# A change to a kernel

A Trainium2 kernel in raw Bass. Each change is traced through the code before it is run; then its result is given, and at the end why.

## The inputs

From the reference program:

~~~python
kernel_name = 'mk_gps_d1_gnn_r8_9501a9'
~~~

The reference program's inputs, by name, type and shape:

~~~text
x: float32 [6250, 256]
src: int32 [100000]
dst: int32 [100000]
edge_weight: float32 [100000]
L0_gnn_W: float32 [4, 256, 64]
L0_gnn_a_self: float32 [4, 64]
L0_gnn_a_neigh: float32 [4, 64]
L0_gnn_bias: float32 [4, 64]
L0_mix_w_qkv: float32 [256, 1536]
L0_mix_w_out: float32 [512, 256]
L0_mix_b_out: float32 [256]
L0_ffn_gate_w: float32 [256, 16]
L0_ffn_gate_b: float32 [16]
L0_ffn_w1: float32 [16, 256, 512]
L0_ffn_b1: float32 [16, 512]
L0_ffn_w2: float32 [16, 512, 256]
L0_ffn_b2: float32 [16, 256]
L0_ffn_gamma: float32 [256]
L0_ffn_beta: float32 [256]
~~~

## The kernel

This version passes the check below. Parts that the changes do not touch are left out, as marked.

~~~python
import math
from contextlib import ExitStack
import concourse.bass as bass
from concourse import mybir
P = 128
ALU = mybir.AluOpType
ACT = mybir.ActivationFunctionType
AX = mybir.AxisListType.X
F32 = mybir.dt.float32
I32 = mybir.dt.int32
U32 = mybir.dt.uint32
BF16 = mybir.dt.bfloat16
EPS = 1e-5
ds = bass.ds
# ... lines 15 to 17 left out
    def enter(self, turn, per, first=0):
        self.base, self.local, self.turn, self.per = self.base + self.local - first * per, 0, turn, per
        self.first = first
# ... lines 21 to 37 left out
FAR = 2.0 ** 100
FAR = 2.0 ** 100
def nodes_and_sort(nc, ctx, a, m):
    N, D = a["x"].shape
    H, _, FO = a["W"].shape
    HF = H * FO
# ... lines 44 to 50 left out
    FEAT = HF + 2 * H
    X, ident = m["X"], m["ident"]
    E = a["src"].shape[0]
# ... lines 54 to 59 left out
    def sb(name, shape, dt=F32):
        return ctx.enter_context(nc.sbuf_tensor(name, shape, dt))
# ... lines 62 to 82 left out
    attn = inside(6 * width + PAIRS * P, 2, HF)
    assert PAIRS * P + 2 * HF + 512 <= 2 * width
# ... lines 85 to 89 left out
    wtmp = sb("wtmp", [P, HF])
# ... lines 91 to 102 left out
    feat_sb = sb("feat_sb", [P, 2, HF + H])
# ... lines 104 to 110 left out
    mask = inside(6 * width + PAIRS * P + 2 * HF, 512)
# ... lines 112 to 163 left out
    early, slots, at, spare = [], [[] for _ in range(NT)], 0, EARLY
# ... lines 165 to 168 left out
    for i in range(NT):
        spare = min(spare + SLOT - (STATS if i % GT == 2 and i // GT + 1 < GROUPS else 0.0), 2 * SLOT)
        while at < len(plan) and cost[plan[at][0]] <= spare:
            if plan[at][0] == "turn" and slots[i]:
                break
            slots[i].append(plan[at])
# ... lines 175 to 193 left out
    with nc.Block() as block:
        @block.sync
        def _(sp):
            sp.wait_ge(e_zero, 4)
            done = WHOLE * P
            rows, over = (E - done) // P, (E - done) % P
            for name, t in (("src", srcb), ("dst", dstb), ("ew", wgt[:, 0, :])):
                sp.dma_start(t[:, 0:WHOLE], a[name][0:done].rearrange("(p f) -> p f", f=WHOLE)).then_inc(e_in, 16)
                sp.dma_start(t[0:rows, WHOLE:WIDE], a[name][done:done + rows * P].rearrange("(p f) -> p f", f=P)).then_inc(e_in, 16)
                sp.dma_start(t[rows:rows + 1, WHOLE:WHOLE + over],
                             a[name][done + rows * P:E].rearrange("(u f) -> u f", u=1)).then_inc(e_in, 16)
# ... lines 205 to 239 left out
            def chain(ins):
                split.step(ins)
                pool.wait_ge(split.sem, split.value())
# ... lines 243 to 248 left out
        def copy_weights(act, entry):
            kind, k, arg, buf, late, without, n = entry
            if kind == "swap":
                cols = slice(0, live(k, arg >= 7))
# ... lines 253 to 256 left out
                nc.scalar.activation(wgt[:, 1 - buf, cols], wgt[:, buf, cols], ACT.Copy).then_inc(w_copied, 1)
        def weights_back(act, entry, during):
# ... lines 259 to 262 left out
            if during:
                act.wait_ge(w_turned, 2 * n["turn"] + 1)
                nc.scalar.activation(to[:, 0:512], p_s[:], ACT.Copy).then_inc(w_back, 1)
                act.wait_ge(w_turned, 2 * n["turn"] + 2)
                if arg:
                    width = live(k, True) - 512
                    nc.scalar.activation(to[:, 512:512 + width], p_s[:, 0:width], ACT.Copy).then_inc(w_back, 1)
                else:
                    ins = nc.scalar.activation(to[:, 512:WHOLE], p_s[:, 0:256], ACT.Copy)
                    if not without:
                        ins = nc.scalar.activation(to[0:LATE, WHOLE:WIDE], p_s[0:LATE, 256:384], ACT.Copy)
                    ins.then_inc(w_back, 1)
            else:
                act.wait_ge(w_turned, 2 * n["turn"] + 2)
                width = live(k, True) if arg else WHOLE
                ins = nc.scalar.activation(to[:, 0:width], p_vv[:, 0:width], ACT.Copy)
                if not arg and not without:
                    ins = nc.scalar.activation(to[0:LATE, WHOLE:WIDE], p_vv[0:LATE, WHOLE:WIDE], ACT.Copy)
                ins.then_inc(w_back, 2)
        @block.scalar
        def _(act):
            act.dma_start(wqkv[:], a["wqkv"].rearrange("(b p) n -> p b n", p=P)).then_inc(w_in, 16)
            for h in range(H):
                act.dma_start(wgat[:, :, h * FO:(h + 1) * FO],
                              a["W"][h].rearrange("(b p) o -> p b o", p=P)).then_inc(w_in, 16)
            act.dma_start(attn[:, 1, :], a["a_self"].rearrange("(u h) o -> u (h o)", u=1).to_broadcast([P, HF])).then_inc(w_in, 16)
            act.dma_start(attn[:, 0, :], a["a_neigh"].rearrange("(u h) o -> u (h o)", u=1).to_broadcast([P, HF])).then_inc(w_in, 16)
            act.dma_start(wout[:], a["w_out"].rearrange("(g p) n -> p g n", p=P)).then_inc(w_in, 16)
            act.dma_start(bout[:], a["b_out"].rearrange("(u n) -> u n", u=1)).then_inc(w_in, 16)
            def spread(g):
                t = slice(tiles_of(g)[0], tiles_of(g)[-1] + 1)
# ... lines 294 to 298 left out
            for g in range(PAIRS):
                act.wait_ge(wq_turned, g + 1)
                nc.scalar.activation(wqT[:, g, :], p_first[g % 2][:, 0:D], ACT.Copy).then_inc(wqT_copied, 1)
            def copy_t(i):
# ... lines 303 to 306 left out
                nc.scalar.activation(xnT_s[:, i % 2, :, :], p_t[:, 0:D].rearrange("p (b n) -> p b n", b=KB),
                                     ACT.Copy).then_inc(t_copied, 1)
            def stage(i):
# ... lines 310 to 312 left out
                nc.scalar.activation(table[:, i, :], p_f[:, HF + H:FEAT], ACT.Copy)
                nc.scalar.activation(feat_sb[:, i % 2, :], p_f[:, 0:HF + H], ACT.Copy).then_inc(f_staged, 1)
            def squares_of(i):
# ... lines 316 to 319 left out
                nc.scalar.activation(k_sb[:, i % KB3, :], p_k[par], ACT.Copy).then_inc(k_copied, 1)
# ... lines 321 to 324 left out
            def roots(i):
# ... lines 326 to 328 left out
                nc.scalar.activation(std[:, i % 2, :], var[:, i % 2, :], ACT.Sqrt, bias=eps[:, 0:1],
                                     scale=1.0 / 64).then_inc(std_made, 1)
            spread(0)
            copy_t(0)
            for i in range(NT):
# ... lines 334 to 336 left out
                for at, entry in enumerate(slots[i]):
# ... lines 338 to 341 left out
                if not slots[i] and i:
# ... lines 343 to 347 left out
            for g in range(PAIRS):
                act.wait_ge(t_done, g + 1)
                nc.scalar.activation(t_sb[:, g, :], p_v[g % 2][:, 0:D], ACT.Copy).then_inc(tt_copied, 1)
            act.wait_ge(g_done, 1)
            for b in range(KB):
                nc.scalar.activation(G[:, b, :], p_k[b][:, 0:D], ACT.Copy, scale=1.0 / N).then_inc(g_copied, 1)
# ... lines 354 to 357 left out
        def _(dve):
            def chain(ins):
                link.step(ins)
                dve.wait_ge(link.sem, link.value())
# ... lines 362 to 376 left out
            def weights_prepared():
                dve.wait_ge(w_in, 16 * (5 + H))
                for b in range(KB):
# ... lines 380 to 382 left out
                    chain(nc.vector.tensor_tensor(kv, kv, wmean[:].unsqueeze(2).to_broadcast([P, 2 * MH, 64]), ALU.subtract))
                for b in range(KB):
                    for s in range(2):
                        w = wgat[:, b, 0:HF]
                        chain(nc.vector.tensor_tensor(wtmp[:], w, attn[:, s, :], ALU.mult))
                        chain(nc.vector.tensor_reduce(wgat[:, b, HF + s * H:HF + (s + 1) * H],
                                                      wtmp[:].rearrange("p (h o) -> p h o", o=FO), AX, ALU.add))
                dve.sem_inc(weights_done, 1)
            def take_stats(g):
                tiles = tiles_of(g)
                t = slice(tiles[0], tiles[-1] + 1)
# ... lines 394 to 408 left out
            def invert(g):
                t = slice(tiles_of(g)[0], tiles_of(g)[-1] + 1)
# ... lines 411 to 439 left out
            def sign(entry):
                kind, k, _, buf, late, without, n = entry
                after(n)
                cols = key[:, buf, :]
                if k == 1:
                    parts = [halves(cols, 1)[0]]
                elif k < 7:
                    v = cols.rearrange("p (g b a c) -> p g b a c", b=2, a=2, c=1 << (k - 1))
                    parts = [v[:, :, 0, 1, :], v[:, :, 1, 0, :]]
                elif k == 7:
                    parts = [halves(cols, 6)[0]]
                elif k == 15:
                    parts = [cols[:, 128:384], cols[:, 640:WHOLE]]
                elif k == 16:
                    parts = [cols[:, 256:WHOLE]]
                elif k == LOG:
                    parts = [cols[:, 0:512]]
                else:
                    width = LIVE if k < 11 else WHOLE
                    v = cols[:, 0:width].rearrange("p (g b a c) -> p g b a c", b=2, a=2, c=1 << (k - 8))
                    parts = [v[:, :, 0, 1, :], v[:, :, 1, 0, :]]
                    if k == 11:
                        parts.append(cols[:, WHOLE:WHOLE + LATE // 2])
                for part in parts:
                    ins = nc.vector.tensor_scalar(part, part, -1.0, None, ALU.mult)
                if k == 7:
                    ins.then_inc(half_signed, 1)
                    dve.wait_ge(half_signed, 1)
                    ins = nc.vector.tensor_scalar(cols, cols, parity[:, 0:1], None, ALU.mult)
                ins.then_inc(signed, 1)
                dve.wait_ge(signed, n["sign"] + 1)
            def swap(entry):
# ... lines 472 to 477 left out
                if turned and bit == 9:
                    both = [(slice(0, LIVE - 512), slice(512, LIVE), slice(0, LIVE - 512))]
                    kept = slice(LIVE - 512, 512)
                elif turned and bit == 8:
                    both = [(slice(0, 256), slice(256, 512), slice(0, 256)),
                            (slice(512, 512 + LATE), slice(WHOLE, LIVE), slice(256, 256 + LATE))]
                    kept = slice(512 + LATE, WHOLE)
                else:
                    whole = WHOLE if turned and k >= 16 and bit >= 4 else width
                    both, kept = [], slice(whole, LIVE) if whole < width else None
# ... lines 488 to 504 left out
                if whole:
                    ins = nc.vector.copy_predicated(
                        paired(w2[:, 0:whole], bit),
                        mk.bitcast(U32).unsqueeze(2).to_broadcast([P, whole >> (bit + 1), 2, 1 << bit]),
# ... lines 509 to 525 left out
            def scale_v(i):
# ... lines 527 to 532 left out
                nc.vector.tensor_tensor(v_sb[:, i % KB3, :].rearrange("p (h o) -> p h o", o=64),
                                        p_v[par].rearrange("p (h o) -> p h o", o=64),
                                        rkv[:, par, :].unsqueeze(2).to_broadcast([P, MH, 64]), ALU.mult).then_inc(v_scaled, 1)
# ... lines 536 to 540 left out
            for i in range(NT):
                if i % GT == 4 and i // GT + 1 < GROUPS:
                    invert(i // GT + 1)
                for entry in slots[i][0:1]:
# ... lines 545 to 547 left out
                for entry in slots[i][1:2]:
# ... lines 549 to 551 left out
                for entry in slots[i][2:]:
# ... lines 553 to 558 left out
            for half in range(2):
                r = slice(half * 64, half * 64 + 64)
# ... lines 561 to 567 left out
        def _(pe):
# ... lines 569 to 640 left out
            def dots(i):
                pe.wait_ge(k_copied, i + 1)
                pe.wait_ge(v_scaled, i + 1)
                for g in range(PAIRS):
                    cols = slice(g * P, (g + 1) * P)
                    last = nc.tensor.matmul(p_dots[:, g, :], v_sb[:, i % KB3, cols], k_sb[:, i % KB3, cols],
# ... lines 647 to 649 left out
            for i in range(NT):
                project(i, [entry for entry in slots[i] if entry[0] == "turn"])
# ... lines 652 to 698 left out
SB = 32
HB = SB // 2
RB = 2
def edge_stream(nc, ctx, a, m):
    N = a["x"].shape[0]
    H, FO = a["a_self"].shape
    HF = H * FO
    NT = -(-N // P)
    NSB = m["NSB"]
    TURNS = NSB // RB
    RING = 4
    HS = H * SB
    GP = 8
    LANES = HB * P
    NCH = -(-a["src"].shape[0] // P)
    Q = -(-(NCH + 1) // P)
    CH, PAIRS = Q * P, m["PAIRS"]
    QJ, half, LOW = -(-PAIRS // P), PAIRS // 2, (1 << 13) - 1
    assert NT <= 1 << TILE_BITS and PACK * TILE_BITS <= 24 and QJ <= Q and NCH < CH <= 1024 and half <= 512
    assert NSB % RB == 0 and SB % RING == 0 and SB % PACK == 0 and HS == P
    acc, ident = m["acc"], m["ident"]
    pair_rel, pair_w, pair_idx = m["pair_rel"], m["pair_w"], m["pair_idx"]
    def sb(name, shape, dt=F32):
        return ctx.enter_context(nc.sbuf_tensor(name, shape, dt))
    def ps(name, shape, dt=F32):
        return ctx.enter_context(nc.psum_tensor(name, shape, dt))
    def sem(name):
        return m["sems"].enter_context(nc.semaphore(name))
    def split(t):
        return t.rearrange("p (b n) -> p b n", b=2)
    rows = m["rows_in"]
    idx = sb("idx_a", [P, 2 * RB, HB], I32)
    onehot, spread = m["onehot"], m["spread"]
    hot_t = sb("hot_t", [P, LANES], BF16)
# ... lines 733 to 739 stand in the diff
    from_first = sb("from_first", [HS, P])
    from_last = sb("from_last", [HS, P])
    max_f, max_b, top = sb("max_f", [HS, P]), sb("max_b", [HS, P]), sb("seg_top", [HS, P])
    arg = sb("arg", [HS, P])
    carry_col = sb("carry_col", [HS, 2])
    pens = sb("pens", [1, 2, H, SB + 1])
    edge_max = sb("edge_max", [1, 2 * H, SB + 1])
    run_f = sb("run_f", [1, H * (SB + 1)])
# ... lines 748 to 758 stand in the diff
    at, half_p = 4 * CH, P // 2
    srcB = big[:, at:at + CH].rearrange("p (q l) -> p q l", l=P)
    dstB = big[:, at + CH:at + 2 * CH].rearrange("p (q l) -> p q l", l=P)
    at += 2 * CH
    passes = big[:, at:at + Q * half].bitcast(BF16).rearrange("p (q n) -> p q n", q=Q)
    pick = big[:, at:at + Q * PAIRS].rearrange("p (q n) -> p q n", q=Q)
    rel = big[:, at + Q * PAIRS:at + (Q + 1) * PAIRS]
    at += (Q + 1) * PAIRS
    turned = big[:, at:at + QJ * half_p].bitcast(BF16).rearrange("p (q l) -> p q l", l=P)
    at += QJ * half_p
    word = big[0:1, at:at + PAIRS // PACK]
    assert at + PAIRS // PACK <= NT * (HF + H)
    line = onehot.rearrange("p g s l -> p (g s l)")
    iota_f, tile_f = line[:, 0:CH], line[:, CH:CH + PAIRS]
    chunk_f = hot_t[:].bitcast(F32)[:, 0:PAIRS]
    one, joined = spare_k[0:1, 0:PAIRS], spare_w[0:1, 0:PAIRS + 1]
    both = [keys[0:1, 0:PAIRS], iota_f[0:1, 0:PAIRS]]
    last = big[0:1, 4 * CH:4 * CH + PAIRS]
    place_f, step_f, step_i = sb("place_f", [P, Q]), sb("step_f", [P, Q]), sb("step_i", [P, Q], I32)
    ahead, ones_b = sb("ahead", [P, Q]), sb("ones_b", [P, P], BF16)
    zero = sb("zero_col", [P, 1])
    prep_made, passes_made, chunk_done, chunk_copied = sem("prep_made"), sem("passes_made"), sem("chunk_done"), sem("chunk_copied")
    pick_ready, codes_ready, pair_done, pair_copied = sem("pick_ready"), sem("codes_ready"), sem("pair_done"), sem("pair_copied")
    rel_ready, rel_flipped, flip_copied, last_rel_done = sem("rel_ready"), sem("rel_flipped"), sem("flip_copied"), sem("last_rel_done")
    rel_stored, links_made, zeroed = sem("rel_stored"), sem("links_made"), sem("zeroed")
    lane_made = sem("lane_made")
    idx_filled, gathered = sem("idx_filled"), [sem(f"rows{i}") for i in range(RB)]
# ... lines 786 to 789 left out
    carry_made, drop_made, col_turned, arg_made, arg_turned, ex_made = (
        sem("carry_made"), sem("drop_made"), sem("col_turned"), sem("arg_made"), sem("arg_turned"), sem("ex_made"))
    hot_made, scaled, faded, summed, added, started = (
        sem("hot_made"), sem("scaled"), sem("faded"), sem("summed"), sem("added"), sem("acc_started"))
# ... lines 794 to 804 left out
    def tiles_of(eng_type, word, count):
        _, words = nc.values_load_multi_w_load_instructions(
            m["pair_tiles"][0:1, ds(word, count)], engines=(eng_type,),
            min_val=0, max_val=(1 << (PACK * TILE_BITS)) - 1,
            skip_runtime_bounds_check_because="PACK tiles of TILE_BITS bits each")
# ... lines 810 to 816 left out
    with nc.Block() as block:
        @block.sync
        def _(sp):
            def spread_out(j):
                wait_turn(sp, hot_t_made, j)
                sp.dma_start(spread[:], m["code_d"][ds(j * LANES, LANES)].rearrange("(u l) -> u l", u=1)
                             .to_broadcast([P, LANES])).then_inc(spread_in, 16)
            def rel_out(k):
                wait_turn(sp, rel_copied, 2 * k)
                for h in range(H):
                    sp.dma_start(rel_rows[h * SB:(h + 1) * SB, :],
                                 m["code_d"][ds(k * (2 * LANES), 2 * LANES)].rearrange("(s l) -> s l", l=P)).then_inc(rel_in, 16)
            sp.wait_ge(flip_copied, 2)
# ... lines 830 to 853 left out
        def _(pool):
# ... lines 855 to 857 left out
                           allow_small_or_imprecise_dtypes=True).then_inc(prep_made, 1)
            nc.gpsimd.memset(ones_b[:], 1.0).then_inc(prep_made, 1)
            nc.gpsimd.memset(zero[:], 0.0).then_inc(prep_made, 1)
            nc.gpsimd.iota(lane[:], pattern=[[1, P]], base=0, channel_multiplier=0,
                           allow_small_or_imprecise_dtypes=True).then_inc(lane_made, 1)
            nc.gpsimd.iota(place[:], pattern=[[0, 1]], base=0, channel_multiplier=1,
                           allow_small_or_imprecise_dtypes=True).then_inc(lane_made, 1)
            with pool.Fori(0, TURNS) as turn:
                for part in range(2 * RB):
                    wait_apart(pool, idx_filled, 2 * RB * turn + (part + 1), passed)
                    b, lo = part // 2, part % 2 * HB
                    for s in range(HB):
                        nc.gpsimd.indirect_dma_start(
                            out=rows[:, b, lo + s, :], out_offset=None, in_=m["feat_d"],
                            in_offset=bass.IndirectOffsetOnAxis(idx[:, part, s:s + 1].bitcast(U32), 0)).then_inc(gathered[b], 16)
        @block.scalar
        def _(act):
            def fill(j, part):
                wait_turn(act, summed, (j - 2 * RB + 1) * HB + RING, RING + 1)
                nc.scalar.activation(idx[:, part, :], pair_idx[:, ds(j * HB, HB)], ACT.Copy).then_inc(idx_filled, 1)
            def head(k):
                act.wait_ge(rel_in, 16 * H * (k + 1))
                wait_turn(act, head_ready, k)
                nc.scalar.activation(far_rel[:], rel_rows[:], ACT.Copy, scale=FAR).then_inc(rel_copied, 1)
                act.wait_ge(rel_copied, 2 * k + 1)
                wait_turn(act, arg_made, k)
                nc.scalar.activation(from_first[:], rel_rows[:], ACT.Identity, bias=far_rel[:, 0:1],
                                     scale=-FAR).then_inc(rel_copied, 1)
# ... lines 886 to 901 stand in the diff
                act.wait_ge(chunk_done, 1)
                nc.scalar.activation(chunk_f[:, b * half:(b + 1) * half], wide[0][:, b * 512:b * 512 + half],
                                     ACT.Copy).then_inc(chunk_copied, 1)
            def take(count, out, bank):
                act.wait_ge(pair_done, count)
                nc.scalar.activation(out, bank, ACT.Copy).then_inc(pair_copied, 1)
            take(1, pair_idx[:, 0:half], wide[1][:, 0:half])
            act.wait_ge(pair_copied, 1)
            for j in range(4):
                fill(j, j)
            take(3, pair_w[:, 0:half], wide[3][:, 0:half])
            act.wait_ge(rel_flipped, 1)
            nc.scalar.activation(turned[:, 0:PAIRS // P, :], wide[2][:, 0:PAIRS // P * P].rearrange("p (q l) -> p q l", l=P),
                                 ACT.Copy).then_inc(flip_copied, 1)
            rest = PAIRS - PAIRS // P * P
            nc.scalar.activation(turned[0:rest, PAIRS // P, :], wide[2][0:rest, PAIRS // P * P:PAIRS // P * P + P],
                                 ACT.Copy).then_inc(flip_copied, 1)
            take(4, pair_w[:, half:PAIRS], wide[3][:, 512:512 + half])
            take(5, pair_idx[:, half:PAIRS], wide[1][:, 512:512 + half])
            act.wait_ge(links_made, 1)
            act.wait_ge(rel_stored, 32)
            for lo in range(0, NT, 7):
                ins = nc.scalar.activation(acc[:, lo:lo + 7, :].rearrange("p t d -> p (t d)"),
                                           zero[:, 0:1].to_broadcast([P, 7 * (HF + H)]), ACT.Copy)
            ins.then_inc(zeroed, 1)
            head(0)
            exponents(0, 0)
# ... lines 929 to 936 left out
        def _(pe):
            for _ in range(RING):
                pe.sem_inc(summed, 1)
            def look_up(k, half, tile, lookups):
                for s in lookups:
# ... lines 942 to 946 left out
                    ins = nc.tensor.matmul(p_self[:, at * 3 * H:(at + 1) * 3 * H], hot_t[:, s * P:(s + 1) * P],
                                           m["score_parts"][:, ds(tile(s), 1), :, :].rearrange("p t c h -> p (t c h)"),
# ... lines 949 to 951 left out
            def turn_z(k):
                wait_turn(pe, arg_made, k)
                wait_apart(pe, z_made, k + 1, crossed)
                nc.tensor.transpose(p_z[0:HS, 0:P], flat(z[:]), ident[:]).then_inc(z_turned, 1)
            def turn_ends(k):
                wait_apart(pe, ends_made, k + 1, crossed)
                nc.tensor.transpose(p_row[0:1, 0:HS], max_f[:, P - 1:P], ident[:])
                nc.tensor.transpose(p_row[0:1, HS:2 * HS], max_b[:, 0:1], ident[:]).then_inc(row_turned, 1)
            def turn_carry(k):
                wait_apart(pe, carry_made, k + 1, crossed)
                nc.tensor.transpose(p_row[0:HS, 256:257], flat(carry_f[:]), ident[0:1, 0:1])
                nc.tensor.transpose(p_row[0:HS, 257:258], flat(carry_b[:]), ident[0:1, 0:1]).then_inc(col_turned, 1)
            def turn_arg(k):
                pe.wait_ge(drop_made, k + 1)
                pe.wait_ge(hot_made, k * (SB // GP) + 1)
                wait_turn(pe, ex_made, 2 * k)
                nc.tensor.matmul(p_arg[:, HS:HS + H], onehot[0:1, 0, 0, :], drop[:], start=True, stop=True)
                wait_apart(pe, arg_made, k + 1, crossed)
                nc.tensor.transpose(p_arg[:, 0:HS], arg[:], ident[:]).then_inc(arg_turned, 1)
            def add_up(k, b, slots, between=None):
                for s in slots:
                    n = k * SB + s
                    if s % GP == 0:
                        pe.wait_ge(hot_made, k * (SB // GP) + (s // GP + 1))
                    pe.wait_ge(scaled, n + 1)
                    pe.wait_ge(added, n + 1)
                    nc.tensor.matmul(sums[s % RING][:, 0:HF + H], onehot[:, s // GP % 2, s % GP, :], rows[:, b, s, :],
# ... lines 979 to 1009 left out
            for q in range(Q):
                pe.wait_ge(passes_made, q + 1)
                for b in range(2):
                    ins = nc.tensor.matmul(wide[0][:, b * 512:b * 512 + half], ones_b[:], passes[:, q, b * half:(b + 1) * half],
                                           start=(q == 0), stop=(q == Q - 1))
            ins.then_inc(chunk_done, 1)
            def product(data, bank, b):
                cols = slice(b * half, (b + 1) * half)
                for q in range(Q):
                    ins = nc.tensor.matmul(bank[:, b * 512:b * 512 + half], data[:, q, :], pick[:, q, cols],
# ... lines 1020 to 1024 left out
            product(dstB, wide[1], 0).then_inc(pair_done, 1)
            pe.wait_ge(codes_ready, 2)
            product(srcB, wide[2], 0)
            pe.wait_ge(pick_ready, 2)
            product(srcB, wide[2], 1).then_inc(pair_done, 1)
            product(in_w, wide[3], 0).then_inc(pair_done, 1)
            pe.wait_ge(rel_ready, 1)
            for b in range(2):
                ins = nc.tensor.matmul(wide[0][0:1, b * 512:b * 512 + half], ident[:, P - 1:P],
                                       rel[:, b * half:(b + 1) * half], start=True, stop=True)
            ins.then_inc(last_rel_done, 1)
            for q in range(QJ):
                width = min(P, PAIRS - q * P)
                ins = nc.tensor.transpose(wide[2][0:width, q * P:(q + 1) * P], rel[:, q * P:q * P + width], ident[:])
            ins.then_inc(rel_flipped, 1)
            product(in_w, wide[3], 1).then_inc(pair_done, 1)
            product(dstB, wide[1], 1).then_inc(pair_done, 1)
            pe.wait_ge(flip_copied, 2)
            first(0)
            turn_z(0)
            pe.wait_ge(pair_copied, 4)
# ... lines 1046 to 1051 left out
        def _(dve):
            def chain(ins):
                fin.step(ins)
                dve.wait_ge(fin.sem, fin.value())
# ... lines 1056 to 1070 left out
            def picks(b):
                dve.wait_ge(chunk_copied, b + 1)
                cols = slice(b * half, (b + 1) * half)
                for q in range(Q):
                    ins = nc.vector.tensor_scalar(pick[:, q, cols], chunk_f[:, cols], place_f[:, q:q + 1], None, ALU.is_equal)
# ... lines 1076 to 1087 left out
            chain(nc.vector.tensor_copy(m["pair_tiles"][:], word))
            dve.wait_ge(pair_done, 2)
            nc.vector.scalar_tensor_tensor(out=split(rel), in0=split(tile_f), scalar=-float(P),
                                           in1=wide[2].rearrange("p (b n) -> p b n", b=2)[:, :, 0:half],
                                           op0=ALU.mult, op1=ALU.add).then_inc(rel_ready, 1)
            dve.wait_ge(rel_ready, 1)
            nc.vector.tensor_copy(pair_rel[:], rel)
            nc.vector.memset(joined, 0.0)
            for t in (m["pen_l"], m["pen_run"]):
                ins = nc.vector.memset(t[:], -FAR)
            chain(ins)
            dve.wait_ge(last_rel_done, 1)
            chain(nc.vector.tensor_copy(split(last), wide[0][0:1, :].rearrange("p (b n) -> p b n", b=2)[:, :, 0:half]))
            nc.vector.tensor_tensor(one, rel[0:1, :], last, ALU.is_equal)
            chain(nc.vector.tensor_tensor(joined[:, 1:PAIRS], rel[0:1, 1:], last[:, 0:PAIRS - 1], ALU.is_equal))
            nc.vector.tensor_tensor(both[0], one, joined[:, 0:PAIRS], ALU.mult)
            chain(nc.vector.tensor_tensor(both[1], one, joined[:, 1:PAIRS + 1], ALU.mult))
            def penalty(out, flag):
                chain(nc.vector.tensor_scalar(out, flag.rearrange("u (k s) -> u k s", s=SB), 1.0, FAR, ALU.subtract, ALU.mult))
            penalty(m["pen_l"][:, :, 0:SB], joined[:, 0:PAIRS])
            penalty(m["pen_run"][:, :, 0, 1:SB + 1], both[0])
            chain(nc.vector.tensor_scalar(m["pen_run"][:, :, 1, 1:SB], both[1].rearrange("u (k s) -> u k s", s=SB)[:, :, 0:SB - 1],
                                          1.0, FAR, ALU.subtract, ALU.mult))
            dve.sem_inc(links_made, 1)
            for _ in range(RING):
                dve.sem_inc(added, 1)
            nc.vector.memset(apart[:], -FAR).then_inc(started, 1)
            nc.vector.memset(edge_max[:], -FAR).then_inc(started, 1)
# ... lines 1116 to 1128 stand in the diff
                                      .to_broadcast([1, 2, H, SB + 1]))
                dve.wait_ge(rel_copied, 2 * k + 2)
                nc.vector.tensor_tensor(apart[:, 1:P], far_rel[:, 0:P - 1], far_rel[:, 1:P], ALU.subtract)
                nc.vector.tensor_scalar(from_last[:], far_rel[:], far_rel[:, P - 1:P], None,
                                        ALU.subtract).then_inc(head_ready, 1)
# ... lines 1134 to 1142 stand in the diff
                dve.wait_ge(head_ready, k + 1)
                nc.vector.tensor_tensor_scan(max_f[:], apart[:, 0:P], p_z[0:HS, 0:P], -FAR, ALU.add, ALU.max)
                nc.vector.tensor_tensor_scan(max_b[:, ::-1], apart[:, 1:P + 1][:, ::-1], p_z[0:HS, 0:P][:, ::-1],
                                             -FAR, ALU.add, ALU.max).then_inc(ends_made, 1)
                dve.wait_ge(ends_made, k + 1)
                chain(nc.vector.tensor_tensor(top[:], max_f[:], max_b[:], ALU.max))
            def carries(k):
                step_of = H * (SB + 1)
                before = edge_max[:, 0:H, 0]
                dve.wait_ge(row_turned, k + 1)
                chain(nc.vector.tensor_copy(edge_max[:, :, 1:SB + 1], p_row[0:1, 0:2 * HS].rearrange("p (g s) -> p g s", s=SB)))
                nc.vector.tensor_tensor_scan(run_b[:, 0:step_of][:, ::-1], flat(pens[:, 1, :, :])[:, ::-1],
                                             flat(edge_max[:, H:2 * H, :])[:, ::-1], -FAR, ALU.add, ALU.max)
                chain(nc.vector.tensor_tensor_scan(run_f[:], flat(pens[:, 0, :, :]), flat(edge_max[:, 0:H, :]),
                                                   -FAR, ALU.add, ALU.max))
                upto = run_f[:].rearrange("u (h s) -> u h s", h=H)
                after = run_b[:, 1:step_of + 1].rearrange("u (h s) -> u h s", h=H)
                nc.vector.tensor_tensor(carry_f[:], upto[:, :, 0:SB], m["pen_l"][:, ds(k, 1), 0:SB].to_broadcast([1, H, SB]), ALU.add)
                nc.vector.tensor_tensor(carry_b[:], after[:, :, 1:SB + 1], m["pen_l"][:, ds(k, 1), 1:SB + 1].to_broadcast([1, H, SB]),
                                        ALU.add).then_inc(carry_made, 1)
                chain(nc.vector.scalar_tensor_tensor(out=drop[:], in0=before, scalar=m["pen_l"][:, ds(k, 1), 0:1].rearrange("u k s -> u (k s)"),
                                                     in1=after[:, :, 0], op0=ALU.subtract, op1=ALU.subtract))
                nc.vector.tensor_scalar(drop[:], drop[:], 0.0, None, ALU.min).then_inc(drop_made, 1)
                dve.wait_ge(drop_made, k + 1)
                chain(nc.vector.tensor_copy(before, upto[:, :, SB]))
            def arguments(k):
                dve.wait_ge(col_turned, k + 1)
                chain(nc.vector.tensor_copy(carry_col[:], p_row[0:HS, 256:258]))
                chain(nc.vector.scalar_tensor_tensor(out=top[:], in0=from_first[:], scalar=carry_col[:, 0:1], in1=top[:],
                                                     op0=ALU.add, op1=ALU.max))
                chain(nc.vector.scalar_tensor_tensor(out=top[:], in0=from_last[:], scalar=carry_col[:, 1:2], in1=top[:],
                                                     op0=ALU.add, op1=ALU.max))
# ... lines 1175 to 1196 stand in the diff
                    n = k * SB + s
                    dve.wait_ge(summed, n + (RING + 1))
                    dve.wait_ge(added, n + RING)
                    of = acc[:, ds(tile(s), 1), :].rearrange("p t d -> p (t d)")
                    nc.vector.tensor_tensor(of, of, sums[s % RING][:, 0:HF + H], ALU.add).then_inc(added, 1)
            def step(k, b, turn):
                tile = tiles_of(mybir.EngineType.DVE, k * (SB // PACK), SB // PACK)
# ... lines 1204 to 1221 stand in the diff
                if more:
                    scores(k + 1, 1 - b, turn + b)
                add(k, tile, range(22, 24))
                if more:
                    local_max(k + 1)
                    select(k + 1, 0)
                add(k, tile, range(24, 26))
                if more:
                    carries(k + 1)
                add(k, tile, range(26, 27))
                if more:
                    arguments(k + 1)
                add(k, tile, range(27, SB))
                if more:
                    select(k + 1, 1)
                if there(k + 3):
                    turn_hot(2 * k + 6)
            turn_hot(0)
            turn_hot(1)
            sum_self(0)
            turn_hot(2)
            heads(0)
            scores(0, 0, 0)
            local_max(0)
            select(0, 0)
            carries(0)
            arguments(0)
# ... lines 1249 to 1252 left out
            dve.wait_ge(pair_copied, 4)
# ... lines 1254 to 1261 left out
def finish_and_route(nc, ctx, a, m):
    N, D = a["x"].shape
    H, FO = a["a_self"].shape
    HF = H * FO
    NE, _, F = a["w1"].shape
# ... lines 1267 to 1277 left out
    def sb(name, shape, dt=F32):
        return ctx.enter_context(nc.sbuf_tensor(name, shape, dt))
# ... lines 1280 to 1283 left out
    bias = sb("bias", [P, HF])
# ... lines 1285 to 1295 left out
    both = sb("r_both", [P, 2, GT, NE])
    hot = sb("hot", [P, 2, GT, NE])
    top = sb("top", [P, 2, 2, GT])
    first = sb("first", [P, GT])
# ... lines 1300 to 1315 left out
    fill_at, fill_n = NT * (HF + H), NE * NT
# ... lines 1317 to 1328 left out
    lns, root, scaled, normed = sem("r_ln"), sem("r_root"), sem("r_scaled"), sem("normed")
# ... lines 1330 to 1335 left out
        at = (NE - 1 - e) * EX
# ... lines 1337 to 1340 left out
    early = [e for e in range(NE) if (NE - 1 - e) * EX >= NT * (HF + H)]
    with nc.Block() as block:
        @block.sync
        def _(sp):
            sp.dma_start(bias[:], a["bias"].rearrange("(u h) o -> u (h o)", u=1).to_broadcast([P, HF])).then_inc(bias_in, 16)
            sp.dma_start(gate_w[:], a["gate_w"].rearrange("(b p) e -> p b e", p=P)).then_inc(g_in, 16)
            sp.dma_start(gate_b[:], a["gate_b"].rearrange("(u e) -> u e", u=1).to_broadcast([P, NE])).then_inc(g_in, 16)
# ... lines 1348 to 1390 left out
        def _(act):
# ... lines 1392 to 1394 left out
            def normalise(g):
                act.wait_ge(scaled, g + 1)
                if g >= 2:
                    act.wait_ge(y_stored[g % 2], 16 * (g // 2))
                for s in range(GT):
                    t = g * GT + s
                    nc.scalar.activation(Y[:, g % 2, s, :], X[:, t, :], ACT.Identity, bias=shift[:, t:t + 1],
                                         scale=rstd[:, t:t + 1]).then_inc(normed, 1)
# ... lines 1403 to 1405 left out
            def copies(g):
                for s in range(GT):
# ... lines 1408 to 1411 left out
                    nc.scalar.activation(yT[:, t % 2, :, :], p_y[t % 2][:, 0:D].rearrange("p (b n) -> p b n", b=KB),
                                         ACT.Copy).then_inc(y_copied, 1)
            def weigh(g):
                act.wait_ge(difference, g + 1)
                nc.scalar.activation(top[:, g % 2, 1, :], top[:, g % 2, 1, :], ACT.Exp).then_inc(weight, 1)
# ... lines 1417 to 1467 left out
        def _(dve):
            def chain(ins):
                link.step(ins)
                dve.wait_ge(link.sem, link.value())
            nc.vector.memset(eps[:], EPS)
            nc.vector.memset(sofar[:, 0, 0, :], 0.0)
            chain(nc.vector.tensor_scalar(recip[:], acc[:, :, HF:HF + H], 0.5, None, ALU.max))
            chain(nc.vector.reciprocal(recip[:], recip[:]))
            dve.wait_ge(bias_in, 16)
            def finish(g):
                t = slice(g * GT, (g + 1) * GT)
                f = acc[:, t, 0:HF]
                chain(nc.vector.tensor_tensor(f.rearrange("p t (h o) -> p t h o", o=FO), f.rearrange("p t (h o) -> p t h o", o=FO),
                                              recip[:, t, :].unsqueeze(3).to_broadcast([P, GT, H, FO]), ALU.mult))
                chain(nc.vector.tensor_tensor(f, f, bias[:].unsqueeze(1).to_broadcast([P, GT, HF]), ALU.add))
# ... lines 1483 to 1498 left out
            def scales(g):
                t = slice(g * GT, (g + 1) * GT)
                dve.wait_ge(root, g + 1)
                chain(nc.vector.reciprocal(rstd[:, t], tmp[:, g % 2, 0, :]))
                nc.vector.scalar_tensor_tensor(out=shift[:, t], in0=mean[:, t], scalar=-1.0, in1=rstd[:, t],
                                               op0=ALU.mult, op1=ALU.mult).then_inc(scaled, 1)
            wide = [P, GT, NE]
            experts = iota_e[:].unsqueeze(1).to_broadcast(wide)
            def choose(g):
                dve.wait_ge(gated, (g + 1) * GT)
                nc.vector.tensor_tensor(logits[:], p_gate[g % 2][:, 0:GT * NE].rearrange("p (t e) -> p t e", e=NE),
                                        gate_b[:].unsqueeze(1).to_broadcast(wide), ALU.add).then_inc(logit_made, 1)
                dve.wait_ge(logit_made, g + 1)
                for c in range(2):
                    best = top[:, g % 2, c, :]
                    chain(nc.vector.tensor_reduce(best, logits[:], AX, ALU.max))
                    chain(nc.vector.tensor_tensor(work[:], logits[:], best.unsqueeze(2).to_broadcast(wide), ALU.not_equal))
# ... lines 1516 to 1518 left out
                    chain(nc.vector.tensor_tensor(hot[:, c, :, :], experts, first[:].unsqueeze(2).to_broadcast(wide), ALU.is_equal))
# ... lines 1520 to 1529 left out
            def put(g):
                par = g % 2
                t = slice(g * GT, (g + 1) * GT)
# ... lines 1533 to 1537 left out
                chain(nc.vector.tensor_tensor(place[:], p_place[par][:, 0:GT * NE].rearrange("p (t e) -> p t e", e=NE),
                                              base[:].unsqueeze(1).to_broadcast(wide), ALU.add))
# ... lines 1540 to 1586 left out
def experts(nc, ctx, a, m):
    N, D = a["x"].shape
    NE, _, F = a["w1"].shape
# ... lines 1590 to 1597 left out
    def sb(name, shape, dt=F32):
        return ctx.enter_context(nc.sbuf_tensor(name, shape, dt))
# ... lines 1600 to 1606 left out
    to = sb("x_to", [P, WB], I32)
# ... lines 1608 to 1632 left out
    def owner(eng, slot):
        return eng.value_load(m["owner_i"][0:1, ds(slot, 1)], min_val=0, max_val=NE - 1)
    with nc.Block() as block:
        @block.sync
        def _(sp):
            def step(slot, w, turn):
                e = owner(sp, slot)
                wait_turn(sp, out_ready, slot - 1)
                sp.dma_start(b2[:, w % 2, :], a["b2"][ds(e, 1), :].to_broadcast([P, D])).then_inc(b2_in[w % 2], 16)
# ... lines 1642 to 1662 left out
        def _(act):
            def turn_over(slot, par):
                act.wait_ge(x_turned, slot + 1)
                wait_turn(act, h_done, slot - 1)
                nc.scalar.activation(xT[:, par, :, :], p_x[par][:, 0:D].rearrange("p (b n) -> p b n", b=KB),
                                     ACT.Copy).then_inc(xT_ready, 1)
            def step(slot, w, turn):
# ... lines 1670 to 1673 left out
                for f in range(FB):
                    last = nc.scalar.activation(hT[:, par, f, :], p_h[par][:, f * P:(f + 1) * P], ACT.Relu,
                                                bias=b1T[:, ds(e * FB + f, 1)])
# ... lines 1677 to 1685 left out
        def _(dve):
            def fill(slot, w):
                nc.vector.tensor_copy(idx[:, w:w + 1], m["slot_node"][:, ds(slot, 1)]).then_inc(idx_ready, 1)
            def owners(slot):
                _, es = nc.values_load_multi_w_load_instructions(
                    m["owner_i"][0:1, ds(slot, 2)], engines=(mybir.EngineType.DVE,), min_val=0, max_val=NE - 1,
                    skip_runtime_bounds_check_because="clamped to NE - 1 where the owners are made")
                return es
            def weights(slot, par, e):
                if not isinstance(slot, int) or slot > 1:
                    wait_apart(dve, h_done, slot - 1, crossed)
                mine = resident[:, ds(NE - 1 - e, 1), :].rearrange("p e n -> p (e n)")
                nc.vector.tensor_copy(w1[:, par, :], mine[:, 0:KB * F]).then_inc(w1_ready, 1)
            def second(slot, e):
                if not isinstance(slot, int) or slot > 0:
                    wait_apart(dve, o_done, slot, crossed)
                nc.vector.tensor_copy(w2[:], resident[:, ds(NE - 1 - e, 1), KB * F:EX].rearrange("p e n -> p (e n)")).then_inc(w2_ready, 1)
            def step(slot, w, turn):
# ... lines 1704 to 1714 left out
                nc.vector.tensor_copy(to[:, w:w + 1], m["slot_pair"][:, ds(slot, 1)])
# ... lines 1716 to 1727 left out
        def _(pe):
# ... lines 1729 to 1738 left out
            def up(slot, w, turn):
# ... lines 1740 to 1743 left out
                for f in range(FB):
                    cols = slice(f * P, (f + 1) * P)
                    for b in range(KB):
                        last = nc.tensor.matmul(p_h[par][:, cols], w1[:, par, b * F + f * P:b * F + (f + 1) * P], xT[:, par, b, :],
# ... lines 1748 to 1768 left out
def combine(nc, ctx, a, m):
# ... lines 1770 to 1786 left out
    def sb(name, shape, dt=F32):
        return ctx.enter_context(nc.sbuf_tensor(name, shape, dt))
# ... lines 1789 to 1796 left out
    y_made, summed_c, var_made, rooted, scaled, normed, res_made = (
# ... lines 1798 to 1800 left out
    with nc.Block() as block:
        @block.sync
        def _(sp):
            sp.dma_start(gamma[:], a["gamma"].rearrange("(u d) -> u d", u=1).to_broadcast([P, D])).then_inc(gamma_in, 16)
            sp.dma_start(beta[:], a["beta"].rearrange("(u d) -> u d", u=1).to_broadcast([P, D])).then_inc(beta_in, 16)
# ... lines 1806 to 1823 left out
        def _(pool):
            pool.wait_ge(beta_in, 16)
            for g in range(GROUPS):
                t = slice(g * GT, (g + 1) * GT)
                pool.wait_ge(y_made, g + 1)
                nc.gpsimd.tensor_tensor(X[:, t, :], X[:, t, :], beta[:].unsqueeze(1).to_broadcast([P, GT, D]), ALU.add).then_inc(shifted, 1)
        @block.scalar
        def _(act):
            def inputs(g):
                if g >= YB:
                    act.wait_ge(res_made, g - YB + 1)
                for s in range(GT):
                    t = g * GT + s
                    ins = nc.scalar.activation(Y[:, g % YB, s, :], X[:, t, :], ACT.Identity, bias=m["y_shift"][:, t:t + 1],
                                               scale=m["y_rstd"][:, t:t + 1])
                ins.then_inc(y_made, 1)
            def roots(g):
                t = slice(g * GT, (g + 1) * GT)
                act.wait_ge(var_made, g + 1)
                nc.scalar.activation(tmp[:, 0, t], tmp[:, 1, t], ACT.Sqrt, bias=eps[:, 0:1]).then_inc(rooted, 1)
            def normalise(g):
                act.wait_ge(scaled, g + 1)
                for s in range(GT):
                    t = g * GT + s
                    ins = nc.scalar.activation(Y[:, g % YB, s, :], total(g, s), ACT.Identity, bias=shift[:, t:t + 1],
                                               scale=rstd[:, t:t + 1])
# ... lines 1850 to 1870 left out
        def _(dve):
            def chain(ins):
                link.step(ins)
                dve.wait_ge(link.sem, link.value())
# ... lines 1875 to 1883 left out
            def statistics(g):
# ... lines 1885 to 1888 left out
                t = slice(g * GT, (g + 1) * GT)
# ... lines 1890 to 1898 left out
            def scales(g):
                t = slice(g * GT, (g + 1) * GT)
                dve.wait_ge(rooted, g + 1)
                chain(nc.vector.reciprocal(rstd[:, t], tmp[:, 0, t]))
                nc.vector.tensor_tensor(shift[:, t], mean[:, t], rstd[:, t], ALU.mult).then_inc(scaled, 1)
            def finish(g):
                t = slice(g * GT, (g + 1) * GT)
                dve.wait_ge(normed, g + 1)
                chain(nc.vector.tensor_tensor(Y[:, g % YB, :, :], Y[:, g % YB, :, :], gamma[:].unsqueeze(1).to_broadcast([P, GT, D]), ALU.mult))
# ... lines 1908 to 1921 left out
def gps_layer(nc, a, out):
    N, D = a["x"].shape
    H, FO = a["a_self"].shape
    NE = a["w1"].shape[0]
# ... lines 1926 to 1929 left out
    slots = (2 * NT * P + NE * (P - 1)) // P
    m = {"PAIRS": -(-pairs // (RB * SB)) * RB * SB, "SLOTS": slots + -slots % 4, "out": out}
    for name, rows, width in (("feat_d", NT * P, H * FO + H), ("y_d", NT * P, D), ("moe_d", (2 * NT + P + m["SLOTS"]) * P, D)):
        m[name] = nc.dram_tensor(name, [rows, width], F32).ap()
# ... lines 1934 to 1938 left out
    with ExitStack() as sems, ExitStack() as kept:
# ... lines 1940 to 1947 left out
        with ExitStack() as graph:
            keep(graph, "pair_rel", [P, m["PAIRS"]], BF16)
            keep(graph, "pair_idx", [P, m["PAIRS"]], I32)
            keep(graph, "pair_w", [P, m["PAIRS"]])
# ... lines 1952 to 1960 left out
            width = H * FO + H
# ... lines 1962 to 1968 left out
            m["onehot"] = carve(2 * 8 * P).rearrange("p (g s l) -> p g s l", s=8, l=P)
# ... lines 1970 to 2003 left out
~~~

## The check

Each version is built for the chip and then run in the instruction-level simulator with its race detector on. The run must end, and the outputs must be finite and agree with the reference within bounds. A version can fail by a data race, a semaphore race, a deadlock, NaN or inf, wrong values, a read of memory that it has not written, or a refusal by the build. The simulator fills memory that was never written with NaN and refuses most reads of bytes that still belong to an earlier tile.

## Change 1, to the kernel above

~~~diff
--- before.py
+++ after.py
@@ -733,7 +733,6 @@
     lane = sb("lane", [P, P])
     place = sb("lane_col", [P, 1])
     rel_rows = sb("rel_rows", [HS, P], BF16)
-    z_self = sb("z_self", [P, H, SB])
     z = sb("z", [P, H, SB])
     far_rel = sb("far_rel", [HS, P])
     apart = sb("apart", [HS, P + 1])
@@ -748,11 +747,13 @@
     run_b = sb("run_b", [1, H * (SB + 1) + 1])
     carry_f, carry_b = sb("carry_f", [1, H, SB]), sb("carry_b", [1, H, SB])
     drop = sb("drop", [1, H])
-    fade = sb("fade", [P, H])
     wide = [ps(f"wide{i}", [P, 1024]) for i in range(4)]
     sums = [wide[i // 2][:, i % 2 * 512:i % 2 * 512 + 512] for i in range(RING)]
     p_self, p_z = wide[2][:, 0:SB * 3 * H], wide[2][:, 512:1024]
     p_row, p_arg = wide[3][:, 0:512], wide[3][:, 512:1024]
+    lane_p = wide[2][:, 384:384 + P]
+    z_p = p_z[:, P:P + HS].rearrange("p (h s) -> p h s", h=H)
+    fade_p = p_arg[:, 2 * HS:2 * HS + H]
     big, into = m["big"], m["sorted_in"]
     keys, weights = m["key"][:, into, :], m["wgt"][:, into, :]
     spare_k, spare_w = m["key"][:, 1 - into, :], m["wgt"][:, 1 - into, :]
@@ -886,16 +887,28 @@
             def exponents(k, b):
                 act.wait_ge(arg_turned, k + 1)
                 wait_turn(act, faded, k)
-                nc.scalar.activation(fade[:], p_arg[:, HS:HS + H], ACT.Exp).then_inc(ex_made, 1)
+                nc.scalar.activation(fade_p, p_arg[:, HS:HS + H], ACT.Exp).then_inc(ex_made, 1)
                 nc.scalar.activation(rows[:, b, :, HF:HF + H].rearrange("p s h -> p h s"),
                                      p_arg[:, 0:HS].rearrange("p (h s) -> p h s", s=SB), ACT.Exp).then_inc(ex_made, 1)
+            def scale(k, b, slots):
+                for s in slots:
+                    for h in range(H):
+                        cols = slice(h * FO, (h + 1) * FO)
+                        ins = nc.scalar.activation(rows[:, b, s, cols], rows[:, b, s, cols], ACT.Copy,
+                                                   scale=rows[:, b, s, HF + h:HF + h + 1])
+                    ins.then_inc(scaled, 1)
             def step(k, b, turn):
+                act.wait_ge(ex_made, 2 * k + 2)
+                scale(k, b, range(0, 6))
                 if there(k + 1) and not (isinstance(k, int) and k == 0):
                     fill(2 * k + 3, (2 * b + 3) % (2 * RB))
+                scale(k, b, range(6, 12))
                 if there(k + 1):
                     head(k + 1)
+                scale(k, b, range(12, 24))
                 if there(k + 2):
                     fill(2 * k + 4, 2 * b)
+                scale(k, b, range(24, SB))
                 if there(k + 1):
                     exponents(k + 1, 1 - b)
             for b in range(2):
@@ -1116,13 +1129,15 @@
             nc.vector.memset(run_b[:], -FAR).then_inc(started, 1)
             dve.wait_ge(started, 3)
             dve.wait_ge(lane_made, 2)
+            dve.wait_ge(flip_copied, 2)
+            chain(nc.vector.tensor_copy(lane_p, lane[:]))
             def turn_hot(j):
                 dve.wait_ge(spread_in, 16 * (j + 1))
                 wait_turn(dve, half_looked, j)
                 nc.vector.tensor_scalar(hot_t[:], spread[:], place[:, 0:1], None, ALU.is_equal).then_inc(hot_t_made, 1)
             def sum_self(k):
                 dve.wait_ge(half_looked, 2 * k + 2)
-                nc.vector.tensor_reduce(z_self[:].rearrange("p h s -> p s h"),
+                nc.vector.tensor_reduce(z_p.rearrange("p h s -> p s h"),
                                         p_self.rearrange("p (s c h) -> p s h c", c=3, h=H), AX, ALU.add).then_inc(self_summed, 1)
             def heads(k):
                 nc.vector.tensor_copy(pens[:], m["pen_run"][:, ds(k, 1), :, :].rearrange("u k d s -> u (k d) s").unsqueeze(2)
@@ -1134,9 +1149,9 @@
             def scores(k, b, turn):
                 dve.wait_ge(gathered[b], (turn + 1) * (SB * 16))
                 dve.wait_ge(self_summed, k + 1)
-                chain(nc.vector.tensor_tensor(z[:], z_self[:], rows[:, b, :, HF:HF + H].rearrange("p s h -> p h s"), ALU.add))
-                chain(nc.vector.scalar_tensor_tensor(out=z[:], in0=z[:], scalar=0.2, in1=z[:], op0=ALU.mult, op1=ALU.max))
-                nc.vector.tensor_tensor(z[:], z[:], pair_w[:, ds(k * SB, SB)].unsqueeze(1).to_broadcast([P, H, SB]),
+                chain(nc.vector.tensor_tensor(z_p, z_p, rows[:, b, :, HF:HF + H].rearrange("p s h -> p h s"), ALU.add))
+                chain(nc.vector.scalar_tensor_tensor(out=z_p, in0=z_p, scalar=0.2, in1=z_p, op0=ALU.mult, op1=ALU.max))
+                nc.vector.tensor_tensor(z[:], z_p, pair_w[:, ds(k * SB, SB)].unsqueeze(1).to_broadcast([P, H, SB]),
                                         ALU.mult).then_inc(z_made, 1)
             def local_max(k):
                 dve.wait_ge(z_turned, k + 1)
@@ -1175,22 +1190,16 @@
                 nc.vector.tensor_tensor(arg[:], p_z[0:HS, 0:P], top[:], ALU.subtract).then_inc(arg_made, 1)
             def select(k, g):
                 wait_turn(dve, summed, k * SB + (g - 1) * GP + RING, RING + 1)
-                nc.vector.tensor_tensor(onehot[:, g % 2, :, :], lane[:].unsqueeze(1).to_broadcast([P, GP, P]),
+                nc.vector.tensor_tensor(onehot[:, g % 2, :, :], lane_p.unsqueeze(1).to_broadcast([P, GP, P]),
                                         pair_rel[:, ds(k * SB + g * GP, GP)].unsqueeze(2).to_broadcast([P, GP, P]),
                                         ALU.is_equal).then_inc(hot_made, 1)
-            def scale(k, b, g):
-                dve.wait_ge(ex_made, 2 * k + 2)
-                group = rows[:, b, g * GP:(g + 1) * GP, :]
-                feat = group[:, :, 0:HF].rearrange("p s (h o) -> p s h o", o=FO)
-                nc.vector.tensor_tensor(feat, feat, group[:, :, HF:HF + H].unsqueeze(3).to_broadcast([P, GP, H, FO]),
-                                        ALU.mult).then_inc(scaled, GP)
             def fade_row(k, tile):
                 dve.wait_ge(ex_made, 2 * k + 1)
                 dve.wait_ge(added, k * SB + RING)
                 of = acc[:, ds(tile(0), 1), :].rearrange("p t d -> p (t d)")
                 nc.vector.tensor_tensor(of[:, 0:HF].rearrange("p (h o) -> p h o", o=FO), of[:, 0:HF].rearrange("p (h o) -> p h o", o=FO),
-                                        fade[:].unsqueeze(2).to_broadcast([P, H, FO]), ALU.mult)
-                nc.vector.tensor_tensor(of[:, HF:HF + H], of[:, HF:HF + H], fade[:], ALU.mult).then_inc(faded, 1)
+                                        fade_p.unsqueeze(2).to_broadcast([P, H, FO]), ALU.mult)
+                nc.vector.tensor_tensor(of[:, HF:HF + H], of[:, HF:HF + H], fade_p, ALU.mult).then_inc(faded, 1)
                 dve.wait_ge(faded, k + 1)
             def add(k, tile, slots):
                 for s in slots:
@@ -1204,18 +1213,14 @@
                 more, later = there(k + 1), there(k + 2)
                 if more:
                     sum_self(k + 1)
-                scale(k, b, 0)
                 fade_row(k, tile)
-                scale(k, b, 1)
                 add(k, tile, range(0, 8))
                 select(k, 2)
-                scale(k, b, 2)
                 add(k, tile, range(8, 11))
                 if later:
                     turn_hot(2 * k + 5)
                 add(k, tile, range(11, 16))
                 select(k, 3)
-                scale(k, b, 3)
                 if more:
                     heads(k + 1)
                 add(k, tile, range(16, 22))
~~~

### Trace

1. Hunks in order.
 - z_self and fade leave SBUF.
 - New PSUM views: `lane_p` is wide[2] columns 384:512, `z_p` is p_z columns P:P+HS, and `fade_p` is p_arg columns 2*HS:2*HS+H.
 - `exponents` writes `fade_p`.
 - A new ACT `scale` increments `scaled` per slot, split 0-6, 6-12, 12-24, 24-32 in ACT `step`.
 - DVE waits `flip_copied` 2 and copies lane into `lane_p`.
 - `sum_self` and `scores` work in `z_p`, and `select` reads `lane_p`.
 - DVE `scale` goes, with its `ex_made` 2k+2 wait, and `fade_row` reads `fade_p`.

2. Shapes. `HS == P` with SB = 32 gives H = 4. Each `wide[i]` is 1024 fp32 per partition, two banks. p_self is 384 columns, so `lane_p` fills 384:512 of that same bank (wide[2] first half). p_z is wide[2] second half, with `z_p` at bank columns 128:256, beside the transpose output 0:128. p_arg is wide[3] second half: arg transpose 0:128, drop 128:132, `fade_p` 256:260. No bytes overlap, but three banks now carry extra traffic.

3. Is `lane_p` written before its first read, and after earlier users? wide[2] is last read in preparation by the two ACT copies into `turned`, each incrementing `flip_copied`. DVE waits for 2, then copies and chains. The first look-up needs `hot_t`, which `turn_hot(0)` makes later on DVE. Whether `look_up` waits on `hot_t_made` stands in lines left out, but it must read that tile. Later p_self matmuls name columns 0:384 only; by the Trainium skill's PSUM page a first matmul clears written-bits over the bank, not data. The lane values survive.

4. ACT `scale`: are counts and order right? For k=0, `act.wait_ge(ex_made, 2)` comes after exponents(0,0), so the exps in rows are complete before they serve as scale. Each slot runs four activations on distinct columns, and the last increments `scaled`: 32 per step, as the four old GP increments gave. Slot n raises it to n+1, which `pe.wait_ge(scaled, n + 1)` wants. ACT processes these in queue order, and one engine's increments follow completion of its FIFO instructions. The counts agree.

5. Can ACT and DVE wait on each other? In step k, `fill(2k+4)` waits for summed (2k+1)*16+4, which with the RING offset is slots 0 to 15 of k; ACT has scaled 0 to 23 by then. `head(k+1)` follows slots 0-11 and waits `head_ready` k+1, given in step k-1 or at the start, and `arg_made` k+1, likewise. DVE `heads(k+1)` waits `rel_copied` 2k+4 after add through slot 15. ACT reaches slot 15 only after head(k+1), which needs none of those adds. `exponents(k+1)` comes after all 32 slots, and DVE `arguments(k+1)` needs adds through 26. `faded` k+1 comes from fade_row(k), early. No cycle appears in the printed lines.

6. Each operand. `sum_self` reads p_self and writes `z_p`: one PSUM input, fp32 output. The first `scores` line takes `z_p` and rows: one PSUM input. The second is `scalar_tensor_tensor(out=z_p, in0=z_p, scalar=0.2, in1=z_p, ...)`: both tensor inputs in PSUM. The Trainium skill's PSUM page allows a VectorE instruction at most one tensor input from PSUM and says the second reads as zeros with no error reported. Then max(0.2*z, z) would become max(0.2*z, 0), so a positive z would yield 0.2*z and a negative z 0. That is wrong on the chip. Whether the builder rejects it or the simulator models zeros is not shown. It stays open as a fault of kind H or F.

7. Bank of `fade_p`. ACT `exponents` issues two activations, each with `then_inc(ex_made, 1)`. The second reads `p_arg[:, 0:HS]` in the bank that holds `fade_p`. DVE `fade_row` has `dve.wait_ge(ex_made, 2 * k + 1)`, met after the first alone. For k=0 the value 1 lets DVE read `fade_p` while ACT still reads arg columns of that bank. Is any other wait for 2k+2 in front of it? The old `scale(k, b, 0)` before it waited 2k+2, and that block is deleted. `sum_self(k+1)` waits only on `half_looked`. `added` k*SB+RING is DVE's own previous adds. So nothing orders the second exp with fade_row's PSUM reads. The PSUM page counts two engines on one bank and quadrant as a collision, reads against reads included, at disjoint columns too. This is a bank conflict on printed lines.

8. Bank of `lane_p`. In step k DVE runs `sum_self(k+1)`, freeing p_self, while `hot_t` for half 2k+4 was made at the end of step k-1 by `turn_hot(2*(k-1)+6)`. PE can thus run the look-ups of half 2k+4 into p_self during the adds of step k. DVE `select(k, 2)` reads `lane_p` in that bank after add 0-7, before `turn_hot(2k+5)`, whose `half_looked` wait would cover that half. `select` itself waits only on `summed`. PE's exact interleaving is left out (lines 979 to 1009), but no printed DVE wait separates a matmul write from this read. For k=0, half 4 comes from `turn_hot` outside the printed lines; for a middle k the pattern holds. This is a second conflict, a PE write against a DVE read.

9. Bank of `z_p`. `turn_z` writes p_z after `z_made`, which the last `z_p` read increments; `local_max` waits `z_turned`. sum_self(k+1) writes `z_p` after step k-1's arguments have read p_z. This place closes.

10. Weighing. Step 7 rests wholly on printed lines and opens in the first trip; step 8 repeats in most steps, subject to PE's unseen placement. Step 6 breaks an operand rule, but the page describes it as silent, so a refusal is less likely, and wrong values would show only at the final compare. The forecast is a race report over a PSUM bank shared by two engines, ahead of wrong values; a refusal at build over the two PSUM inputs is the main alternative.

Verdict before the run: it fails with a data race (chance of passing: 17 in 100).

### Result

The version was refused by the build.

~~~text
AssertionError: scalar_tensor_tensor: in0 and in1 cannot both be in PSUM; an instruction reads at most one non-scalar input from PSUM (copy one to SBUF first)
  line 1977, in gps_layer: edge_stream(nc, ctx, a, m)
  line 1064, in edge_stream: @block.vector
  line 1249, in _: scores(0, 0, 0)
  line 1153, in scores: chain(nc.vector.scalar_tensor_tensor(out=z_p, in0=z_p, scalar=0.2, in1=z_p, op0=ALU.mult, op1=ALU.max))
~~~

## Trying a fix

Step 6 found it: the message names line 1153, where `in0=z_p` and `in1=z_p` give `scalar_tensor_tensor` two PSUM inputs. The sum must land in SBUF `z`. Steps 7 and 8 found two bank conflicts, mended too: a fuller `ex_made` wait, and `lane_p` in the `p_z` bank.

~~~diff
--- before.py
+++ after.py
@@ -752,5 +752,5 @@
     p_self, p_z = wide[2][:, 0:SB * 3 * H], wide[2][:, 512:1024]
     p_row, p_arg = wide[3][:, 0:512], wide[3][:, 512:1024]
-    lane_p = wide[2][:, 384:384 + P]
+    lane_p = p_z[:, 2 * P:3 * P]
     z_p = p_z[:, P:P + HS].rearrange("p (h s) -> p h s", h=H)
     fade_p = p_arg[:, 2 * HS:2 * HS + H]
@@ -1150,7 +1150,7 @@
                 dve.wait_ge(gathered[b], (turn + 1) * (SB * 16))
                 dve.wait_ge(self_summed, k + 1)
-                chain(nc.vector.tensor_tensor(z_p, z_p, rows[:, b, :, HF:HF + H].rearrange("p s h -> p h s"), ALU.add))
-                chain(nc.vector.scalar_tensor_tensor(out=z_p, in0=z_p, scalar=0.2, in1=z_p, op0=ALU.mult, op1=ALU.max))
-                nc.vector.tensor_tensor(z[:], z_p, pair_w[:, ds(k * SB, SB)].unsqueeze(1).to_broadcast([P, H, SB]),
+                chain(nc.vector.tensor_tensor(z[:], z_p, rows[:, b, :, HF:HF + H].rearrange("p s h -> p h s"), ALU.add))
+                chain(nc.vector.scalar_tensor_tensor(out=z[:], in0=z[:], scalar=0.2, in1=z[:], op0=ALU.mult, op1=ALU.max))
+                nc.vector.tensor_tensor(z[:], z[:], pair_w[:, ds(k * SB, SB)].unsqueeze(1).to_broadcast([P, H, SB]),
                                         ALU.mult).then_inc(z_made, 1)
             def local_max(k):
@@ -1195,5 +1195,5 @@
                                         ALU.is_equal).then_inc(hot_made, 1)
             def fade_row(k, tile):
-                dve.wait_ge(ex_made, 2 * k + 1)
+                dve.wait_ge(ex_made, 2 * k + 2)
                 dve.wait_ge(added, k * SB + RING)
                 of = acc[:, ds(tile(0), 1), :].rearrange("p t d -> p (t d)")
~~~

Each `scores` instruction now has at most one PSUM input, in the order the passing kernel used. `turn_z`, the only printed loop write to the `p_z` bank, falls between `z_made` and `z_turned`, where no `select` runs. The wait for `2 * k + 2` stood before `fade_row` in the passing kernel, so it should add no cycle. What remains is ACT's new `scale` against left-out PE and SP order, and PSUM accesses there; passing is likelier than not. Chance of passing: 77 in 100.

The patched version passed the check.

The run confirms that the patch as a whole passes and that the placement assertion is gone; it was not run on a chip. The patch cures the fault and gives up the `scores` intermediates in PSUM and `fade_row`'s overlap with the second exp. No run tested the `lane_p` or `ex_made` hunk alone, and step 8's conflict rests on left-out lines. "the only printed loop write to the `p_z` bank" is false: `sum_self` writes `z_p` there.

## Why change 1 failed

The builder applies the operand rule while it emits the instruction: at most one non-scalar input from PSUM. The Trainium skill's PSUM page states the same limit for VectorE. Before the change `z[:]`, an SBUF tile, served as both inputs, and that protected the line. Its neighbours in `scores` were legal after the change, each with one PSUM input beside `rows` or `pair_w`.

On a chip. The build refuses this version, so no program exists and nothing reaches a chip.

The trace in hindsight. Step 6 quoted the right line and the right rule, then left it open "of kind H or F", and step 10 ranked a race above it because the page describes silent zeros. That was the error. An operand rule that depends only on where the two inputs live can be tested when the instruction is emitted, before any schedule exists. Both placements stand in the printed `z_p = p_z[...]` and the printed call, so the fault was open to the build, which comes before any race can be seen.

No run shows the conflict of step 7 or that of step 8, since the failing version was never simulated. The patched version supplies the wait that step 7 found missing, `ex_made` at `2 * k + 2` in `fade_row`, and moves `lane_p` out of the bank of `p_self` into that of `p_z`, which takes away the sharing in step 8.

Nothing shown contradicts step 9: the printed waits order the `z_p` accesses and `p_z`'s transposes, and the patched version keeps `z_p` there.

To carry over. When a change moves a VectorE temporary from SBUF to PSUM, recheck every instruction that reads it for two PSUM tensor inputs, an in-place call with `in0` and `in1` the same view above all, and rank such a fault ahead of any race, since it needs no schedule.
